# A change to a kernel

A Trainium2 kernel in raw Bass. Each change is traced through the code before it is run; then its result is given, and at the end why.

## The inputs

The reference program's inputs, by name, type and shape:

~~~text
L0_attn_x: float32 [4, 2048, 512]
L0_attn_input_weights: float32 [512, 512]
L0_attn_xis: float32 [512]
L0_attn_proj_matrix: float32 [512, 512]
L0_ffn_router_w: float32 [512, 64]
L0_ffn_gate_w: float32 [64, 512, 256]
L0_ffn_up_w: float32 [64, 512, 256]
L0_ffn_down_w: float32 [64, 256, 512]
L0_ffn_shared_gate_w: float32 [512, 256]
L0_ffn_shared_up_w: float32 [512, 256]
L0_ffn_shared_down_w: float32 [256, 512]
~~~

## The kernel

This version passes the check below. Parts that the changes do not touch are left out, as marked.

~~~python
from contextlib import ExitStack
import concourse.bass as bass
from concourse import mybir
ALU = mybir.AluOpType
ACT = mybir.ActivationFunctionType
F32 = mybir.dt.float32
F32R = mybir.dt.float32r
BF16 = mybir.dt.bfloat16
I32 = mybir.dt.int32
U32 = mybir.dt.uint32
AX_X = mybir.AxisListType.X
P = 128
H = 512
HB = H // P
TOKENS = 8192
GROUP = 512
J = GROUP // P
GROUPS = TOKENS // GROUP
E = 64
EG = 8
RG = E // EG
TOP_GROUPS = 4
K = 8
CAP = 256
CB = CAP // P
I = 256
IB = I // P
SCALE = 2.5
EPS = 1e-5
RSQRT_SEED = 0x5F3759DF
SLOTS = E * CAP
SPARE = CAP
ROW = H + E
GU = 2 * HB * I
DN = IB * H
OUTSIDE = 2 * SLOTS
SCATTER = 16 * J * K
class Turn:
    def __init__(self, i, b, odd=0):
        self.i, self.b, self.odd = i, b, odd
        self.n = 2 * i + b
        self.q = 2 * odd + b
    def next(self):
        return Turn(self.i, 1, self.odd) if self.b == 0 else Turn(self.i + 1, 0, 1 - self.odd)
    def prev(self):
        return Turn(self.i, 0, self.odd) if self.b == 1 else Turn(self.i - 1, 1, 1 - self.odd)
def turn(n):
    return Turn(n // 2, n % 2, n // 2 % 2)
def four(i, k):
    return Turn(i + k // 2, k % 2, 1 - k // 2)
def at_least(eng, sem, value):
    if not (isinstance(value, int) and value <= 0):
        eng.wait_ge(sem, value)
def build(nc, x, iw, xis, proj, router_w, gate_w, up_w, down_w, sgate_w, sup_w, sdown_w, out):
    with ExitStack() as ctx:
        def sb(name, shape, dt=F32):
            return ctx.enter_context(nc.sbuf_tensor(name, shape, dt))
        def ps(name, shape):
            return ctx.enter_context(nc.psum_tensor(name, shape, F32))
        def sem(name):
            return ctx.enter_context(nc.semaphore(name))
        rows = nc.dram_tensor("rows", [TOKENS + SPARE, ROW], F32).ap()
        slot_token = nc.dram_tensor("slot_token", [SLOTS, 1], F32).ap()
        ident = sb("ident", [P, P])
        fold = sb("fold", [P, E])
        before = sb("before", [P, P], BF16)
# ... lines 67 to 82 left out
        ab = sb("ab", [P, HB])
        ab2 = sb("ab2", [P, HB])
        corr = sb("corr", [P, HB])
        corr_r = sb("corr_r", [P, HB], F32R)
        corr3 = sb("corr3", [P, HB, 3])
        corr_row = sb("corr_row", [3, H], F32R)
        xbuf = [sb(f"xbuf{b}", [P, J, H]) for b in range(2)]
        xn = sb("xn", [P, J, H])
        xt_hi = [sb(f"xt_hi{b}", [P, HB, GROUP], F32R) for b in range(2)]
        xt_lo = [sb(f"xt_lo{b}", [P, HB, GROUP], F32R) for b in range(2)]
# ... lines 93 to 104 left out
        norm3 = sb("norm3", [P, J, 3])
        norm_row = [sb(f"norm_row{b}", [3, GROUP], F32R) for b in range(2)]
        feat = sb("feat", [P, 2, GROUP])
# ... lines 108 to 143 left out
        iw_raw = raw[1][:, 0:HB * H].rearrange("p (c d) -> p c d", c=HB)
# ... lines 145 to 153 left out
        ptr = ps("ptr", [P, 2, 512])
        pmm2 = ps("pmm", [P, 2, 512])
        pout2 = ps("pout", [P, 2, 512])
        pmm = [pmm2[:, b, :] for b in range(2)]
        pout = [pout2[:, b, :] for b in range(2)]
        plog = ps("plog", [P, 512])
        ppos = ps("ppos", [P, 512])
        ptr_e = ptr[:].rearrange("p a b -> p (a b)").rearrange("p (h c) -> p h c", h=HB)
        ident_made = sem("ident_made")
        consts_made = sem("consts_made")
        ab_made = sem("ab_made")
        iw_norm_made = sem("iw_norm_made")
        pool_step = sem("pool_step")
        xis_loaded = sem("xis_loaded")
        proj_loaded = sem("proj_loaded")
        iw_loaded = sem("iw_loaded")
        router_loaded = sem("router_loaded")
        table_made = sem("table_made")
        xis_turned = sem("xis_turned")
        proj_scaled = sem("proj_scaled")
        corr3_made = sem("corr3_made")
        corr_turned = sem("corr_turned")
        corr_row_made = sem("corr_row_made")
        ab2_exp = sem("ab2_exp")
        ab2_made = sem("ab2_made")
        router_hi_made = sem("router_hi_made")
        router_made = sem("router_made")
        shared_hi_made = sem("shared_hi_made")
        shared_lo_made = sem("shared_lo_made")
# ... lines 183 to 190 left out
        turned = sem("turned")
        xt_hi_made = sem("xt_hi_made")
        xt_lo_made = sem("xt_lo_made")
        norm_row_made = sem("norm_row_made")
        dot_done = sem("dot_done")
        exp_done = sem("exp_done")
# ... lines 197 to 212 left out
        chosen_made = sem("chosen_made")
# ... lines 214 to 246 left out
        def _(sp):
            def load_x(g):
                sp.dma_start(xbuf[g.b][:], x_groups[g.n]).then_inc(x_loaded[g.b], 16)
            def load_gate_up(b, gate, up):
                sp.dma_start(raw[b][:, 0:GU // 2].rearrange("p (c i) -> p c i", c=HB),
                             gate.rearrange("(c p) i -> p c i", p=P)).then_inc(gu_loaded[b], 16)
                sp.dma_start(raw[b][:, GU // 2:GU].rearrange("p (c i) -> p c i", c=HB),
                             up.rearrange("(c p) i -> p c i", p=P)).then_inc(gu_loaded[b], 16)
            def load_down(b, down):
                sp.dma_start(raw[b][:, GU:].rearrange("p (c h) -> p c h", c=IB),
                             down.rearrange("(c p) h -> p c h", p=P)).then_inc(dn_loaded[b], 16)
            def store_xn(g):
                sp.wait_ge(xn_made, g.n + 1)
                sp.dma_start(rows_groups[g.n][:, :, 0:H], xn[:]).then_inc(xn_stored, 16)
            def store_w(g):
                sp.wait_ge(w_made, g.n + 1)
                sp.dma_start(rows_groups[g.n][:, :, H:ROW], weight[:]).then_inc(w_stored, 16)
            def load_residual(g):
                for a in range(2):
                    at_least(sp, out_stored[a], 16 * g.n)
                    sp.dma_start(outs[a][:], x_halves[g.n, a]).then_inc(residual_loaded[a], 16)
            def store_out(g, a):
                sp.wait_ge(out_free, 2 + J * g.n + 2 * a + 2)
                sp.dma_start(out_halves[g.n, a], outs[a][:]).then_inc(out_stored[a], 16)
            def group(g, load=True, last=False):
                load_residual(g)
                if load:
                    load_x(Turn(g.i + 1, g.b))
                if not last:
                    store_xn(g.next())
                store_out(g, 0)
                if not last:
                    store_w(g.next())
                store_out(g, 1)
            sp.dma_start(xis_row[:], xis.rearrange("(c p) -> c p", p=P)).then_inc(xis_loaded, 16)
            sp.dma_start(xbuf[1][:], proj.rearrange("(c p) d -> p c d", p=P)).then_inc(proj_loaded, 16)
            sp.dma_start(iw_raw, iw.rearrange("(c p) d -> p c d", p=P)).then_inc(iw_loaded, 16)
            load_x(turn(0))
            sp.dma_start(router_raw, router_w.rearrange("(c p) e -> p c e", p=P)).then_inc(router_loaded, 16)
            load_gate_up(0, sgate_w, sup_w)
            load_down(0, sdown_w)
            sp.wait_ge(consts_made, 1)
            sp.dma_start(slot_token.rearrange("(e s) o -> e (s o)", s=CAP), no_token).then_inc(table_made, 16)
            for c in range(SPARE // P):
                at = slice(TOKENS + c * P, TOKENS + (c + 1) * P)
                sp.dma_start(rows[at, :], zeros).then_inc(table_made, 16)
                sp.dma_start(out[at, :], zeros[:, 0:H]).then_inc(table_made, 16)
            sp.wait_ge(turned, 2)
            load_x(turn(1))
            sp.wait_ge(turned, 4)
            load_gate_up(1, gate_w[1], up_w[1])
            load_down(1, down_w[1])
            store_xn(turn(0))
            sp.wait_ge(shared_lo_made, 2)
            load_gate_up(0, gate_w[0], up_w[0])
            load_down(0, down_w[0])
            sp.wait_ge(table_made, 16 * (1 + 2 * SPARE // P))
            store_w(turn(0))
            group(turn(0))
# ... lines 306 to 317 left out
            def refill(e):
                b = e.b
                sp.wait_ge(egu_hi_made, e.n - 1)
                sp.wait_ge(egu_lo_made, e.n - 1)
                load_gate_up(b, gate_w[e.n], up_w[e.n])
                sp.wait_ge(edn_hi_made, e.n - 1)
                sp.wait_ge(edn_lo_made, e.n - 1)
                load_down(b, down_w[e.n])
            with sp.Fori(1, E // 2) as i:
                for b in range(2):
                    refill(Turn(i, b))
        @block.scalar
        def _(act):
            copy = ACT.Copy
            def features(s, r, hi, scale=None):
                act.wait_ge(dot_done, HB * s + r + 1)
                at_least(act, feat_lo_made, HB * s + r - 1)
                act.activation(feat[:, r % 2], pmm[r % 2], ACT.Exp).then_inc(exp_done, 1)
                act.wait_ge(exp_done, HB * s + r + 1)
                if scale is None:
                    act.activation(hi[:, r, :], feat[:, r % 2], copy).then_inc(feat_hi_made, 1)
                else:
                    act.activation(hi[:, r, :], feat[:, r % 2], copy, scale=scale).then_inc(feat_hi_made, 1)
            def hidden(g, i):
                act.wait_ge(gate_done, IB * g.n + i + 1)
                at_least(act, hid_made, IB * g.n + i)
                act.activation(gate_t[:], pmm[0], ACT.Tanh, scale=0.5).then_inc(tanh_done, 1)
            def hidden_hi(g, i):
                act.wait_ge(hid_made, IB * g.n + i + 1)
                act.activation(shid_hi[:, i, :], hid[:], copy).then_inc(hid_hi_made, 1)
            def copy_logits(g):
                act.wait_ge(logits_t_done, g.n + 1)
                at_least(act, chosen_made, g.n)
                act.activation(logits_t, plog[:], copy).then_inc(logits_t_made, 1)
            def exp_logits(g):
                act.wait_ge(logits_done, g.n + 1)
                act.activation(expn[:].rearrange("p j e -> p (j e)"), plog[:, 0:J * E], ACT.Exp,
                               scale=-1.0).then_inc(expn_made, 1)
            def hi_half(n, half, dst, psum=ptr):
                act.wait_ge(turned, 2 * n + half + 1)
                act.activation(dst[:, 2 * half:2 * half + 2, :], psum[:], copy).then_inc(xt_hi_made, 1)
            def hi_norm(g):
                act.activation(norm_row[g.b][:], ppos[0:3, :], copy).then_inc(norm_row_made, 1)
            def group(g, last=False):
                nxt = g.next()
                for r in range(HB):
# ... lines 364 to 370 left out
                hidden_hi(g, 0)
                if not last:
                    copy_logits(nxt)
                if not last:
                    exp_logits(nxt)
                hidden(g, 1)
                hidden_hi(g, 1)
            act.wait_ge(ab_made, 1)
            act.activation(ab2[:], ab[:], ACT.Exp, scale=2.0).then_inc(ab2_exp, 1)
            act.wait_ge(proj_loaded, 16)
            for r in range(HB // 2):
                ins = act.activation(xbuf[1][:, r, :], xbuf[1][:, r, :], copy, scale=ab[:, r:r + 1])
            ins.then_inc(proj_scaled, 1)
            def square_sum(r):
                ins = act.activation(square[:] if r % 2 == 0 else gate_t[:], iw_raw[:, r, :], ACT.Square,
                                     accum_out=iw_norm[:, r:r + 1])
                if r >= 1:
                    ins.then_inc(iw_norm_made, 1)
                    act.wait_ge(iw_norm_made, r)
            hi_half(0, 0, proj_hi, ptr)
            act.wait_ge(iw_loaded, 16)
            square_sum(0)
            square_sum(1)
            hi_half(0, 1, proj_hi, pmm2)
            square_sum(2)
            square_sum(3)
            act.wait_ge(corr_turned, 1)
            act.activation(corr_row[:], ppos[0:3, :], copy).then_inc(corr_row_made, 1)
            for half in range(2):
                hi_half(1, half, xt_hi[1], (pout2, ptr)[half])
            hi_norm(turn(1))
            act.wait_ge(router_loaded, 16)
            act.activation(router[:, :, 0:E], router_raw, copy).then_inc(router_hi_made, 1)
            act.wait_ge(ab2_made, 1)
            features(0, 0, wt_hi, scale=ab2[:, 0:1])
            act.wait_ge(gu_loaded[0], 32)
            act.activation(sgu_hi[:], raw[0][:, 0:GU], copy).then_inc(shared_hi_made, 1)
            features(0, 1, wt_hi, scale=ab2[:, 1:2])
            features(0, 2, wt_hi, scale=ab2[:, 2:3])
# ... lines 410 to 415 left out
            act.wait_ge(dn_loaded[0], 16)
            act.activation(sdn_hi[:], raw[0][:, GU:], copy).then_inc(shared_hi_made, 1)
            group(turn(0))
            group(turn(1))
# ... lines 420 to 424 left out
            def gate_up_hi(e):
                act.wait_ge(gu_loaded[e.b], 32 * (e.i + (2 if e.b == 0 else 1)))
                act.activation(egu_hi[e.b], raw[e.b][:, 0:GU], copy).then_inc(egu_hi_made, 1)
            def down_hi(e):
                act.wait_ge(dn_loaded[e.b], 16 * (e.i + (2 if e.b == 0 else 1)))
                act.activation(edn_hi[e.b], raw[e.b][:, GU:], copy).then_inc(edn_hi_made, 1)
            def e_turned_hi(e):
                act.wait_ge(e_turned, e.n + 1)
                act.activation(xt_hi[e.b][:, :, 0:CAP], ptr_e, copy).then_inc(e_xt_hi_made, 1)
            def e_silu(e):
                act.wait_ge(e_gate_done, e.n + 1)
                at_least(act, e_hid_made, e.n)
                act.activation(gate_t[:], pmm[0], ACT.Silu).then_inc(silu_done, 1)
            def e_hidden_hi(e):
                act.wait_ge(e_hid_made, e.n + 1)
                act.activation(hid_hi[:, e.b].rearrange("p a b -> p (a b)"), hid[:], copy).then_inc(
                    e_hid_hi_made, 1)
            def e_out(e):
                act.wait_ge(slot_w_made, e.n + 1)
                at_least(act, added, 16 * CB * (e.n - 1))
                for c in range(CB):
                    act.wait_ge(down_done, CB * e.n + c + 1)
                    act.activation(outs[e.b][:, c], pout[c], copy, scale=slot_w[e.q][:, c:c + 1]).then_inc(
                        e_out_made, 1)
            def stage(e, next_rows=True, next_weights=True, out_prev=True):
                if next_rows:
                    e_turned_hi(e.next())
                if next_weights:
                    gate_up_hi(e.next())
                e_silu(e)
                down_hi(e)
                e_hidden_hi(e)
                if out_prev:
                    e_out(e.prev())
            act.wait_ge(dot_done, HB * (GROUPS + 1))
            gate_up_hi(turn(0))
            act.wait_ge(up_done, IB * GROUPS)
# ... lines 462 to 474 left out
        def _(dve):
            steps = [0]
            def step(ins, base=0, apart=False):
                ins.then_inc(vec_step, 1)
                steps[0] += 1
                dve.wait_ge(vec_step, base + steps[0])
                if apart:
                    dve.memset(wait_carrier[:], 0.0)
            def split_norm(norm, base=0):
                step(dve.tensor_copy(norm_r[:], norm[:]), base)
                dve.tensor_copy(norm3[:, :, 0:2], norm_r[:].bitcast(F32).unsqueeze(2).to_broadcast([P, J, 2]))
                dve.tensor_tensor(norm3[:, :, 2], norm[:], norm_r[:].bitcast(F32), ALU.subtract).then_inc(
                    norm3_made, 1)
            def lo_half(n, half, hi, lo, psum=ptr):
                dve.wait_ge(xt_hi_made, 2 * n + half + 1)
                at = slice(2 * half, 2 * half + 2)
                dve.tensor_tensor(lo[:, at, :], psum[:], hi[:, at, :].bitcast(F32), ALU.subtract).then_inc(
                    xt_lo_made, 1)
            def features_lo(s, r, hi, lo, scale=1.0):
                dve.wait_ge(feat_hi_made, HB * s + r + 1)
                if isinstance(scale, float):
                    ins = dve.tensor_tensor(lo[:, r, :], feat[:, r % 2], hi[:, r, :].bitcast(F32), ALU.subtract)
                else:
                    ins = dve.scalar_tensor_tensor(out=lo[:, r, :], in0=feat[:, r % 2], scalar=scale,
                                                   in1=hi[:, r, :].bitcast(F32), op0=ALU.mult,
                                                   op1=ALU.subtract)
                ins.then_inc(feat_lo_made, 1)
            def moments(g):
                dve.wait_ge(x_loaded[g.b], 16 * (g.i + 1))
                for j in range(J):
                    ins = dve.bn_stats(stats[:, j, :], xbuf[g.b][:, j, :])
                ins.then_inc(moments_made, 1)
            def deviations(g, base):
                dve.wait_ge(moments_made, g.n + 1)
                dve.memset(wait_carrier[:], 0.0)
                for j in range(J):
                    ins = dve.bn_aggr(mean_var[:, j, :], stats[:, j, :])
                step(ins, base)
                step(dve.tensor_scalar(var_eps[:], mean_var[:, :, 1], EPS, None, ALU.add), base)
                step(dve.tensor_scalar(rstd2[:].bitcast(I32), var_eps[:].bitcast(I32), 1, None,
                                       ALU.arith_shift_right), base)
                step(dve.tensor_scalar(rstd[:].bitcast(I32), rstd2[:].bitcast(I32), -1.0,
                                       float(RSQRT_SEED), ALU.mult, ALU.add), base)
                for _ in range(3):
                    step(dve.tensor_tensor(rstd2[:], rstd[:], rstd[:], ALU.mult), base)
                    step(dve.scalar_tensor_tensor(out=rstd2[:], in0=rstd2[:], scalar=-0.5, in1=var_eps[:],
                                                  op0=ALU.mult, op1=ALU.mult), base)
                    step(dve.scalar_tensor_tensor(out=rstd[:], in0=rstd2[:], scalar=1.5, in1=rstd[:],
                                                  op0=ALU.add, op1=ALU.mult), base)
            def normalise(g, base):
                dve.wait_ge(turned, 2 * (g.n + 2))
                at_least(dve, xn_stored, 16 * g.n)
                for j in range(J):
                    ins = dve.tensor_scalar(xn[:, j, :], xbuf[g.b][:, j, :], mean_var[:, j, 0:1],
                                            rstd[:, j:j + 1], ALU.subtract, ALU.mult)
                ins.then_inc(xn_made, 1)
                step(dve.tensor_tensor(rstd2[:], rstd[:], rstd[:], ALU.mult), base)
                step(dve.scalar_tensor_tensor(out=norm[:], in0=mean_var[:, :, 1], scalar=float(H),
                                              in1=rstd2[:], op0=ALU.mult, op1=ALU.mult), base)
                split_norm(norm, base)
            def scores(g, base):
                dve.wait_ge(expn_made, g.n + 1)
                step(dve.tensor_scalar(expn[:], expn[:], 1.0, None, ALU.add), base)
                step(dve.reciprocal(score[:], expn[:]), base)
            def best_in_group(base):
                step(dve.tensor_reduce(gmax[:], score[:].rearrange("p j (g e) -> p (j g) e", e=EG), AX_X,
                                       ALU.max), base)
            def rank_groups(base):
                other = gmax[:].unsqueeze(2).to_broadcast([P, J, RG, RG])
                own = gmax[:].unsqueeze(3).to_broadcast([P, J, RG, RG])
                dve.tensor_tensor(beats[:, :, :, 0:RG], other, own, ALU.is_gt)
                step(dve.tensor_tensor(beats[:, :, :, RG:], other, own, ALU.is_equal), base)
                step(dve.tensor_tensor(beats[:, :, :, RG:], beats[:, :, :, RG:],
                                       lower[:].unsqueeze(1).to_broadcast([P, J, RG, RG]), ALU.mult), base)
                step(dve.tensor_reduce(rank[:], beats[:].rearrange("p j g o -> p (j g) o"), AX_X, ALU.add), base)
            def choose(g, base):
                step(dve.scalar_tensor_tensor(
                    out=masked[:].rearrange("p j (g e) -> p (j g) e", e=EG),
                    in0=rank[:].unsqueeze(2).to_broadcast([P, J * RG, EG]), scalar=float(TOP_GROUPS),
                    in1=score[:].rearrange("p j (g e) -> p (j g) e", e=EG), op0=ALU.is_lt, op1=ALU.mult), base,
                    apart=True)
                for j in range(J):
                    ins = dve.max(top[:, j, :], masked[:, j, :])
                step(ins, base, apart=True)
                for j in range(J):
                    ins = dve.match_replace(taken[:, j, :], top[:, j, :], masked[:, j, :], -1.0)
                step(ins, base)
                dve.tensor_scalar(chosen[:], taken[:], 0.0, None, ALU.is_lt).then_inc(chosen_made, 1)
            def weigh(g, base, counted=False):
                step(dve.tensor_reduce(wsum[:], top[:], AX_X, ALU.add), base)
                step(dve.tensor_scalar(wsum[:], wsum[:], 1e-9, None, ALU.max), base)
                step(dve.reciprocal(wsum[:], wsum[:]), base)
                at_least(dve, w_stored, 16 * g.n)
                step(dve.scalar_tensor_tensor(out=weight[:], in0=taken[:], scalar=0.0, in1=masked[:],
                                              op0=ALU.is_lt, op1=ALU.mult), base)
                dve.scalar_tensor_tensor(out=weight[:], in0=weight[:], scalar=SCALE,
                                         in1=wsum[:].unsqueeze(2).to_broadcast([P, J, E]),
                                         op0=ALU.mult, op1=ALU.mult).then_inc(w_made, 1)
                if not counted:
                    count(base)
            def count(base):
                step(dve.tensor_reduce(nchosen[:], chosen[:].rearrange("p j e -> p e j"), AX_X, ALU.add), base)
            def place(g, base, psum=ppos[:, 0:J * E]):
                pos = psum.rearrange("p (j e) -> p j e", j=J)
                dve.wait_ge(pos_done, g.n + 1)
                dve.tensor_tensor(earlier[1 - g.b][:], earlier[g.b][:], nchosen[:], ALU.add)
                dve.scalar_tensor_tensor(out=masked[:], in0=pos, scalar=float(CAP), in1=chosen[:],
                                         op0=ALU.is_lt, op1=ALU.mult)
                step(dve.tensor_tensor(key[:], expert_base[:].unsqueeze(1).to_broadcast([P, J, E]), pos,
                                       ALU.subtract), base)
                step(dve.tensor_tensor(key[:], key[:], masked[:], ALU.mult), base, apart=True)
                for j in range(J):
                    ins = dve.max(key8[:, j, :], key[:, j, :])
                step(ins, base)
                at_least(dve, scattered[g.b], SCATTER * g.i)
                dve.tensor_scalar(slots[g.b][:], key8[:], -1.0, float(OUTSIDE), ALU.mult, ALU.add).then_inc(
                    slots_made, 1)
            def hidden(g, i, base):
                dve.wait_ge(tanh_done, IB * g.n + i + 1)
                step(dve.scalar_tensor_tensor(out=gate_a[:], in0=gate_t[:], scalar=1.0, in1=pmm[0],
                                              op0=ALU.add, op1=ALU.mult), base)
                dve.wait_ge(up_done, IB * g.n + i + 1)
                at_least(dve, hid_hi_made, IB * g.n + i)
                dve.scalar_tensor_tensor(out=hid[:], in0=gate_a[:], scalar=0.5, in1=pmm[1],
                                         op0=ALU.mult, op1=ALU.mult).then_inc(hid_made, 1)
            def hidden_lo(g, i):
                dve.wait_ge(hid_hi_made, IB * g.n + i + 1)
                dve.tensor_tensor(shid_lo[:, i, :], hid[:], shid_hi[:, i, :].bitcast(F32),
                                  ALU.subtract).then_inc(hid_lo_made, 1)
            def output(g, j):
                dve.wait_ge(out_done, J * g.n + j + 1)
                dve.wait_ge(residual_loaded[j // 2], 16 * (g.n + 1))
                tile = outs[j // 2][:, j % 2, :]
                dve.tensor_tensor(tile, pout[j % 2], tile, ALU.add).then_inc(out_free, 1)
            def group(g, base, before_last=False, last=False):
                nxt = g.next()
                features_lo(1 + g.n, 0, feat_hi, feat_lo)
# ... lines 612 to 623 left out
                outputs(g, base, before_last, last)
            def outputs(g, base, before_last=False, last=False):
                nxt = g.next()
                if not last:
                    scores(nxt, base)
                    best_in_group(base)
                    rank_groups(base)
                hidden(g, 1, base)
                if not last:
                    choose(nxt, base)
                hidden_lo(g, 1)
                if not last:
                    weigh(nxt, base)
                output(g, 0)
                if not last:
                    place(nxt, base)
                output(g, 1)
                if last:
                    gate_up_lo(turn(0))
                    dve.wait_ge(slot_rows_turned, 1)
                    dve.tensor_copy(slot_cols[:], plog[:, 0:P]).then_inc(slot_cols_made, 1)
                elif not before_last:
                    moments(Turn(g.i + 1, g.b))
                output(g, 2)
                if last:
                    gate_up_lo(turn(1))
                output(g, 3)
            def gate_up_lo(e):
                dve.wait_ge(egu_hi_made, e.n + 1)
                dve.tensor_tensor(egu_lo[e.b], raw[e.b][:, 0:GU], egu_hi[e.b].bitcast(F32),
                                  ALU.subtract).then_inc(egu_lo_made, 1)
            dve.memset(earlier[0][:], 0.0).then_inc(out_free, 2)
            dve.wait_ge(xis_turned, 1)
            dve.tensor_copy(ab[:], ppos[:, 0:HB]).then_inc(ab_made, 1)
            dve.wait_ge(ab_made, 1)
            step(dve.scalar_tensor_tensor(out=corr[:], in0=ab[:], scalar=-0.5, in1=ab[:], op0=ALU.mult,
                                          op1=ALU.mult))
            step(dve.tensor_copy(corr_r[:], corr[:]))
            dve.tensor_copy(corr3[:, :, 0], corr_r[:].bitcast(F32))
            dve.tensor_copy(corr3[:, :, 2], corr_r[:].bitcast(F32))
            dve.tensor_tensor(corr3[:, :, 1], corr[:], corr_r[:].bitcast(F32), ALU.subtract).then_inc(
                corr3_made, 1)
            dve.wait_ge(proj_loaded, 16)
            for r in range(HB // 2, HB):
                ins = dve.tensor_scalar(xbuf[1][:, r, :], xbuf[1][:, r, :], ab[:, r:r + 1], None, ALU.mult)
            ins.then_inc(proj_scaled, 1)
            dve.wait_ge(ab2_exp, 1)
            dve.tensor_scalar(ab2[:], ab2[:], 1.0 / H, None, ALU.mult).then_inc(ab2_made, 1)
            for half in range(2):
                lo_half(0, half, proj_hi, proj_lo, (ptr, pmm2)[half])
            dve.wait_ge(iw_norm_made, HB - 1)
            split_norm(iw_norm)
            for half in range(2):
                lo_half(1, half, xt_hi[1], xt_lo[1], (pout2, ptr)[half])
            moments(turn(0))
            dve.wait_ge(ab2_made, 1)
            features_lo(0, 0, wt_hi, wt_lo, scale=ab2[:, 0:1])
            deviations(turn(0), 0)
            features_lo(0, 1, wt_hi, wt_lo, scale=ab2[:, 1:2])
            normalise(turn(0), 0)
            dve.wait_ge(router_hi_made, 1)
            dve.tensor_tensor(router[:, :, E:], router_raw, router[:, :, 0:E].bitcast(F32),
                              ALU.subtract).then_inc(router_made, 1)
            moments(turn(1))
            features_lo(0, 2, wt_hi, wt_lo, scale=ab2[:, 2:3])
            for half in range(2):
                lo_half(2, half, xt_hi[0], xt_lo[0], (pout2, ptr)[half])
            features_lo(0, 3, wt_hi, wt_lo, scale=ab2[:, 3:4])
            deviations(turn(1), 0)
            dve.wait_ge(consts_made, 1)
            scores(turn(0), 0)
            def first_group(g, base):
                nxt = g.next()
                features_lo(1, 0, feat_hi, feat_lo)
                best_in_group(base)
                rank_groups(base)
                features_lo(1, 1, feat_hi, feat_lo)
                normalise(nxt, base)
                features_lo(1, 2, feat_hi, feat_lo)
                choose(g, base)
                features_lo(1, 3, feat_hi, feat_lo)
                lo_half(nxt.n + 2, 0, xt_hi[nxt.b], xt_lo[nxt.b])
                dve.wait_ge(chosen_made, 1)
                count(base)
                place(g, base, plog[:, J * E:])
                lo_half(nxt.n + 2, 1, xt_hi[nxt.b], xt_lo[nxt.b])
                hidden(g, 0, base)
                hidden_lo(g, 0)
                weigh(g, base, counted=True)
                outputs(g, base)
            start, per_group = steps[0], 35
            steps[0] = 0
            first_group(turn(0), start)
            start += steps[0] - per_group
            steps[0] = 0
            group(turn(1), start + per_group)
            with dve.Fori(1, GROUPS // 2 - 1) as i:
                for b in range(2):
# ... lines 722 to 728 left out
            def down_lo(e):
                dve.wait_ge(edn_hi_made, e.n + 1)
                dve.tensor_tensor(edn_lo[e.b], raw[e.b][:, GU:], edn_hi[e.b].bitcast(F32),
                                  ALU.subtract).then_inc(edn_lo_made, 1)
            def e_turned_lo(e):
                dve.wait_ge(e_xt_hi_made, e.n + 1)
                dve.tensor_tensor(xt_lo[e.b][:, :, 0:CAP], ptr_e, xt_hi[e.b][:, :, 0:CAP].bitcast(F32),
                                  ALU.subtract).then_inc(e_xt_lo_made, 1)
            def slot_weights(e):
                at_least(dve, e_out_made, CB * (e.n - 3))
                dve.tensor_copy(slot_w[e.q][:].unsqueeze(2), xe[e.b][:, :, bass.ds(H + e.n, 1)]).then_inc(
                    slot_w_made, 1)
            def e_hidden(e):
                dve.wait_ge(silu_done, e.n + 1)
                dve.wait_ge(e_up_done, e.n + 1)
                at_least(dve, e_hid_hi_made, e.n)
                at_least(dve, e_hid_lo_made, e.n)
                dve.tensor_tensor(hid[:], gate_t[:], pmm[1], ALU.mult).then_inc(e_hid_made, 1)
            def e_hidden_lo(e):
                dve.wait_ge(e_hid_hi_made, e.n + 1)
                dve.tensor_tensor(hid_lo[:, e.b].rearrange("p a b -> p (a b)"), hid[:],
                                  hid_hi[:, e.b].rearrange("p a b -> p (a b)").bitcast(F32),
                                  ALU.subtract).then_inc(e_hid_lo_made, 1)
            def stage(e, next_rows=True, next_weights=True):
                if next_rows:
                    e_turned_lo(e.next())
                    slot_weights(e.next())
                if next_weights:
                    gate_up_lo(e.next())
                e_hidden(e)
                down_lo(e)
                e_hidden_lo(e)
# ... lines 761 to 770 left out
        def _(pe):
            def products(psum, pairs, first=True, final=True):
                for n, (lh, ll, rh, rl) in enumerate(pairs):
                    pe.matmul(psum, lh, rh, start=first and n == 0, stop=False)
                    pe.matmul(psum, lh, rl, start=False, stop=False)
                    ins = pe.matmul(psum, ll, rh, start=False, stop=final and n == len(pairs) - 1)
                return ins
            def turn_half(n, src, half, small=None, psum=ptr, free=None):
                at_least(pe, xt_lo_made, 2 * n + half if free is None else free)
                for h in range(2):
                    for j in range(J):
                        at = (2 * half + h) * P
                        ins = pe.transpose(psum[:, h, j * P:(j + 1) * P], src[:, j, at:at + P], ident[:])
                if small is not None:
                    for j in range(J):
                        ins = pe.transpose(ppos[0:3, j * P:(j + 1) * P], small[:, j, :], ident[:])
                ins.then_inc(turned, 1)
            def dots(s, r, hi, lo, row):
                at = slice(r * P, (r + 1) * P)
                products(pmm[r % 2], [(proj_hi[:, d, at], proj_lo[:, d, at], hi[:, d, :], lo[:, d, :])
                                         for d in range(HB)], final=False)
                pe.matmul(pmm[r % 2], corr_row[:, at], row[:], start=False, stop=True).then_inc(dot_done, 1)
            def dense_dots(g):
                pe.wait_ge(xt_lo_made, 2 * (g.n + 2) + 2)
                pe.wait_ge(norm_row_made, g.n + 2)
                for r in range(HB):
                    if r < 2:
                        at_least(pe, hid_made, IB * g.n)
                    pe.wait_ge(exp_done, HB * (g.n + 1) + r - 1)
                    dots(1 + g.n, r, xt_hi[g.b], xt_lo[g.b], norm_row[g.b])
            def shared_products(g, i, m, blocks=range(HB)):
                if 0 not in blocks:
                    pass
                elif i == 0:
                    pe.wait_ge(exp_done, HB * (g.n + 2) - 1 + m)
                else:
                    pe.wait_ge(hid_made, IB * g.n + 1)
# ... lines 808 to 814 left out
            def logits(g):
                pe.wait_ge(xt_lo_made, 2 * (g.n + 2) + 2)
                at_least(pe, expn_made, g.n)
                for h in range(HB):
                    for part in (xt_hi, xt_lo):
                        ins = pe.matmul(plog[:], router[:, h, :], part[g.b][:, h, :],
                                        start=(h == 0 and part is xt_hi),
                                        stop=(h == HB - 1 and part is xt_lo))
                ins.then_inc(logits_t_done, 1)
            def fold_logits(g):
                pe.wait_ge(logits_t_made, g.n + 1)
                for j in range(J):
                    ins = pe.matmul(plog[:, j * E:(j + 1) * E], logits_t[:, j * P:(j + 1) * P], fold[:],
                                    start=True, stop=True)
                ins.then_inc(logits_done, 1)
            def positions(g, psum=ppos[:, 0:J * E]):
                pe.wait_ge(chosen_made, g.n + 1)
                pe.wait_ge(norm_row_made, g.n + 2)
                at_least(pe, slots_made, g.n)
                pos = psum.rearrange("p (j e) -> p j e", j=J)
                pe.matmul(pos, before[:], chosen[:], start=True, stop=False)
                for k in range(1, J):
                    pe.matmul(pos[:, k:, :], ones[:], chosen[:, 0:J - k, :], start=False, stop=False)
                pe.matmul(pos, ones[:], earlier[g.b][:].unsqueeze(1).to_broadcast([P, J, E]), start=False,
                          stop=True).then_inc(pos_done, 1)
            def attention(g, j):
                at = slice(j * P, (j + 1) * P)
                pe.wait_ge(feat_lo_made, HB * (g.n + 2))
                pe.wait_ge(out_free, J * g.n + j + 1)
                products(pout[j % 2], [(feat_hi[:, r, at], feat_lo[:, r, at], wt_hi[:, r, :], wt_lo[:, r, :])
                                          for r in range(HB)], final=False)
            def shared_down(g, j):
                at = slice(j * P, (j + 1) * P)
                pe.wait_ge(hid_lo_made, IB * (g.n + 1))
                products(pout[j % 2], [(shid_hi[:, i, at], shid_lo[:, i, at], sdn_hi[:, i * H:(i + 1) * H],
                                           sdn_lo[:, i * H:(i + 1) * H]) for i in range(IB)],
                         first=False).then_inc(out_done, 1)
            def output(g, j):
                attention(g, j)
                shared_down(g, j)
# ... lines 855 to 889 left out
            def last_group(g):
# ... lines 891 to 898 left out
                shared_down(g, 1)
                output(g, 2)
                pe.wait_ge(slot_rows_loaded, 16)
                pe.wait_ge(expn_made, GROUPS)
                pe.transpose(plog[:, 0:P], slot_rows, ident[:]).then_inc(slot_rows_turned, 1)
                output(g, 3)
            pe.wait_ge(ident_made, 1)
            pe.wait_ge(xis_loaded, 16)
            pe.transpose(ppos[:, 0:HB], xis_row[:], ident[0:HB, 0:HB]).then_inc(xis_turned, 1)
            pe.wait_ge(proj_scaled, 2)
            turn_half(0, xbuf[1], 0, free=0)
            turn_half(0, xbuf[1], 1, psum=pmm2, free=0)
            pe.wait_ge(corr3_made, 1)
            for r in range(HB):
                ins = pe.transpose(ppos[0:3, r * P:(r + 1) * P], corr3[:, r, :], ident[:])
            ins.then_inc(corr_turned, 1)
            pe.wait_ge(iw_loaded, 16)
            turn_half(1, iw_raw, 0, psum=pout2, free=0)
            pe.wait_ge(norm3_made, 1)
            pe.wait_ge(corr_row_made, 1)
            turn_half(1, iw_raw, 1, norm3, free=1)
            pe.wait_ge(xt_lo_made, 4)
            pe.wait_ge(norm_row_made, 1)
            for r in range(HB):
                if r >= 2:
                    pe.wait_ge(exp_done, r - 1)
                if r == HB - 1:
                    pe.wait_ge(xn_made, 1)
                    turn_half(2, xn, 0, psum=pout2, free=3)
                    pe.wait_ge(norm3_made, 2)
                    turn_half(2, xn, 1, norm3, free=4)
                dots(0, r, xt_hi[1], xt_lo[1], norm_row[1])
            pe.wait_ge(router_made, 1)
            logits(turn(0))
            pe.wait_ge(consts_made, 1)
# ... lines 934 to 941 left out
            def e_turn(e):
                pe.wait_ge(gathered[e.b], 16 * CB * (e.i + 1))
                at_least(pe, e_xt_lo_made, e.n)
                for h in range(HB):
                    for c in range(CB):
                        ins = pe.transpose(ptr_e[:, h, c * P:(c + 1) * P], xe[e.b][:, c, h * P:(h + 1) * P],
                                           ident[:])
                ins.then_inc(e_turned, 1)
            def e_gate_up(e, parts=(0, 1)):
                pe.wait_ge(e_xt_lo_made, e.n + 1)
                pe.wait_ge(egu_lo_made, e.n + 1)
                at_least(pe, e_hid_made, e.n)
                for m in parts:
                    for i in range(IB):
                        at = [slice(m * HB * I + h * I + i * P, m * HB * I + h * I + (i + 1) * P)
                              for h in range(HB)]
                        ins = products(pmm[m][:, i * CAP:(i + 1) * CAP], [
                            (egu_hi[e.b][:, at[h]], egu_lo[e.b][:, at[h]], xt_hi[e.b][:, h, 0:CAP],
                             xt_lo[e.b][:, h, 0:CAP]) for h in range(HB)])
                    ins.then_inc((e_gate_done, e_up_done)[m], 1)
            def e_down(e):
                pe.wait_ge(e_hid_lo_made, e.n + 1)
                pe.wait_ge(edn_lo_made, e.n + 1)
                for c in range(CB):
                    at_least(pe, e_out_made, CB * (e.n - 1) + c + 1)
                    at = slice(c * P, (c + 1) * P)
                    products(pout[c], [
                        (hid_hi[:, e.b, i, at], hid_lo[:, e.b, i, at], edn_hi[e.b][:, i * H:(i + 1) * H],
                         edn_lo[e.b][:, i * H:(i + 1) * H]) for i in range(IB)]).then_inc(down_done, 1)
# ... lines 971 to 993 left out
            def step(ins):
                ins.then_inc(pool_step, 1)
                steps[0] += 1
            def wait_apart(sem, value, sink=pool_sink):
                pool.wait_ge(sem, value)
                pool.tensor_tensor(sink[:], pool_carrier[:], pool_carrier[:], ALU.add)
# ... lines 1000 to 1044 left out
            def gather(e, copied):
                pool.tensor_copy(gidx[e.b][:], slot_cols[:, bass.ds(CB * e.n, CB)]).then_inc(idx_copied, 1)
                wait_apart(idx_copied, copied)
                for c in range(CB):
                    pool.indirect_dma_start(
                        out=xe[e.b][:, c, :], out_offset=None, in_=rows,
                        in_offset=bass.IndirectOffsetOnAxis(ap=gidx[e.b][:, c:c + 1], axis=0),
                        bounds_check=last_row, oob_is_err=True).then_inc(gathered[e.b], 16)
            def add_rows(e, copied):
                at_least(pool, added, 16 * CB * e.n)
                pool.wait_ge(e_out_made, CB * (e.n + 1))
                pool.tensor_copy(sidx[e.b][:], slot_cols[:, bass.ds(CB * e.n, CB)]).then_inc(idx_copied, 1)
                wait_apart(idx_copied, copied)
                for c in range(CB):
                    pool.indirect_dma_start(
                        out=out, out_offset=bass.IndirectOffsetOnAxis(ap=sidx[e.b][:, c:c + 1], axis=0),
                        in_=outs[e.b][:, c, :], in_offset=None, bounds_check=last_row,
                        oob_is_err=True, compute_op=ALU.add).then_inc(added, 16)
# ... lines 1063 to 1072 left out
            def stage(e):
                wait_apart(slot_w_made, e.n + 2, pool_sink2)
                nxt = e.next()
                gather(Turn(nxt.i + 1, nxt.b), GROUPS + 2 * e.n + 3)
                add_rows(e.prev(), GROUPS + 2 * e.n + 4)
# ... lines 1078 to 1083 left out
_INS = ['L0_attn_x', 'L0_attn_input_weights', 'L0_attn_xis', 'L0_attn_proj_matrix', 'L0_ffn_router_w',
        'L0_ffn_gate_w', 'L0_ffn_up_w', 'L0_ffn_down_w', 'L0_ffn_shared_gate_w', 'L0_ffn_shared_up_w',
        'L0_ffn_shared_down_w']
def kernel(**inputs):
# ... lines 1088 to 1093 left out
    for name in _INS:
        a = _np.ascontiguousarray(inputs[name])
        arrays[f"in_{name}_dram"] = a
        args.append(nc.dram_tensor(f"in_{name}_dram", a.shape, _mybir.dt.from_np(a.dtype), kind="ExternalInput").ap())
    args.append(nc.dram_tensor("out_0_dram", (TOKENS + SPARE, H), _mybir.dt.from_np(_np.dtype("float32")),
# ... lines 1099 to 1103 left out
~~~

## The check

Each version is built for the chip and then run in the instruction-level simulator with its race detector on. The run must end, and the outputs must be finite and agree with the reference within bounds. A version can fail by a data race, a semaphore race, a deadlock, NaN or inf, wrong values, a read of memory that it has not written, or a refusal by the build. The simulator fills memory that was never written with NaN and refuses most reads of bytes that still belong to an earlier tile.

## Change 1, to the kernel above

~~~diff
--- before.py
+++ after.py
@@ -163,6 +163,7 @@
         consts_made = sem("consts_made")
         ab_made = sem("ab_made")
         iw_norm_made = sem("iw_norm_made")
+        iw_norm_turned = sem("iw_norm_turned")
         pool_step = sem("pool_step")
         xis_loaded = sem("xis_loaded")
         proj_loaded = sem("proj_loaded")
@@ -170,7 +171,6 @@
         router_loaded = sem("router_loaded")
         table_made = sem("table_made")
         xis_turned = sem("xis_turned")
-        proj_scaled = sem("proj_scaled")
         corr3_made = sem("corr3_made")
         corr_turned = sem("corr_turned")
         corr_row_made = sem("corr_row_made")
@@ -332,7 +332,7 @@
             def features(s, r, hi, scale=None):
                 act.wait_ge(dot_done, HB * s + r + 1)
                 at_least(act, feat_lo_made, HB * s + r - 1)
-                act.activation(feat[:, r % 2], pmm[r % 2], ACT.Exp).then_inc(exp_done, 1)
+                act.activation(feat[:, r % 2], pmm[r % 2], ACT.Exp, scale=ab[:, r:r + 1]).then_inc(exp_done, 1)
                 act.wait_ge(exp_done, HB * s + r + 1)
                 if scale is None:
                     act.activation(hi[:, r, :], feat[:, r % 2], copy).then_inc(feat_hi_made, 1)
@@ -377,10 +377,6 @@
                 hidden_hi(g, 1)
             act.wait_ge(ab_made, 1)
             act.activation(ab2[:], ab[:], ACT.Exp, scale=2.0).then_inc(ab2_exp, 1)
-            act.wait_ge(proj_loaded, 16)
-            for r in range(HB // 2):
-                ins = act.activation(xbuf[1][:, r, :], xbuf[1][:, r, :], copy, scale=ab[:, r:r + 1])
-            ins.then_inc(proj_scaled, 1)
             def square_sum(r):
                 ins = act.activation(square[:] if r % 2 == 0 else gate_t[:], iw_raw[:, r, :], ACT.Square,
                                      accum_out=iw_norm[:, r:r + 1])
@@ -390,14 +386,14 @@
             hi_half(0, 0, proj_hi, ptr)
             act.wait_ge(iw_loaded, 16)
             square_sum(0)
-            square_sum(1)
             hi_half(0, 1, proj_hi, pmm2)
-            square_sum(2)
-            square_sum(3)
+            for half in range(2):
+                hi_half(1, half, xt_hi[1], (pout2, ptr)[half])
+            for r in range(1, HB):
+                square_sum(r)
             act.wait_ge(corr_turned, 1)
             act.activation(corr_row[:], ppos[0:3, :], copy).then_inc(corr_row_made, 1)
-            for half in range(2):
-                hi_half(1, half, xt_hi[1], (pout2, ptr)[half])
+            act.wait_ge(iw_norm_turned, 1)
             hi_norm(turn(1))
             act.wait_ge(router_loaded, 16)
             act.activation(router[:, :, 0:E], router_raw, copy).then_inc(router_hi_made, 1)
@@ -560,7 +556,7 @@
                     ins = dve.match_replace(taken[:, j, :], top[:, j, :], masked[:, j, :], -1.0)
                 step(ins, base)
                 dve.tensor_scalar(chosen[:], taken[:], 0.0, None, ALU.is_lt).then_inc(chosen_made, 1)
-            def weigh(g, base, counted=False):
+            def weigh(g, base):
                 step(dve.tensor_reduce(wsum[:], top[:], AX_X, ALU.add), base)
                 step(dve.tensor_scalar(wsum[:], wsum[:], 1e-9, None, ALU.max), base)
                 step(dve.reciprocal(wsum[:], wsum[:]), base)
@@ -570,9 +566,6 @@
                 dve.scalar_tensor_tensor(out=weight[:], in0=weight[:], scalar=SCALE,
                                          in1=wsum[:].unsqueeze(2).to_broadcast([P, J, E]),
                                          op0=ALU.mult, op1=ALU.mult).then_inc(w_made, 1)
-                if not counted:
-                    count(base)
-            def count(base):
                 step(dve.tensor_reduce(nchosen[:], chosen[:].rearrange("p j e -> p e j"), AX_X, ALU.add), base)
             def place(g, base, psum=ppos[:, 0:J * E]):
                 pos = psum.rearrange("p (j e) -> p j e", j=J)
@@ -656,30 +649,26 @@
             dve.wait_ge(xis_turned, 1)
             dve.tensor_copy(ab[:], ppos[:, 0:HB]).then_inc(ab_made, 1)
             dve.wait_ge(ab_made, 1)
-            step(dve.scalar_tensor_tensor(out=corr[:], in0=ab[:], scalar=-0.5, in1=ab[:], op0=ALU.mult,
-                                          op1=ALU.mult))
+            step(dve.tensor_scalar(corr[:], ab[:], -0.5, None, ALU.mult))
             step(dve.tensor_copy(corr_r[:], corr[:]))
             dve.tensor_copy(corr3[:, :, 0], corr_r[:].bitcast(F32))
             dve.tensor_copy(corr3[:, :, 2], corr_r[:].bitcast(F32))
             dve.tensor_tensor(corr3[:, :, 1], corr[:], corr_r[:].bitcast(F32), ALU.subtract).then_inc(
                 corr3_made, 1)
-            dve.wait_ge(proj_loaded, 16)
-            for r in range(HB // 2, HB):
-                ins = dve.tensor_scalar(xbuf[1][:, r, :], xbuf[1][:, r, :], ab[:, r:r + 1], None, ALU.mult)
-            ins.then_inc(proj_scaled, 1)
             dve.wait_ge(ab2_exp, 1)
             dve.tensor_scalar(ab2[:], ab2[:], 1.0 / H, None, ALU.mult).then_inc(ab2_made, 1)
             for half in range(2):
                 lo_half(0, half, proj_hi, proj_lo, (ptr, pmm2)[half])
+            for half in range(2):
+                lo_half(1, half, xt_hi[1], xt_lo[1], (pout2, ptr)[half])
             dve.wait_ge(iw_norm_made, HB - 1)
             split_norm(iw_norm)
-            for half in range(2):
-                lo_half(1, half, xt_hi[1], xt_lo[1], (pout2, ptr)[half])
             moments(turn(0))
             dve.wait_ge(ab2_made, 1)
             features_lo(0, 0, wt_hi, wt_lo, scale=ab2[:, 0:1])
             deviations(turn(0), 0)
             features_lo(0, 1, wt_hi, wt_lo, scale=ab2[:, 1:2])
+            dve.wait_ge(iw_norm_turned, 1)
             normalise(turn(0), 0)
             dve.wait_ge(router_hi_made, 1)
             dve.tensor_tensor(router[:, :, E:], router_raw, router[:, :, 0:E].bitcast(F32),
@@ -703,13 +692,11 @@
                 choose(g, base)
                 features_lo(1, 3, feat_hi, feat_lo)
                 lo_half(nxt.n + 2, 0, xt_hi[nxt.b], xt_lo[nxt.b])
-                dve.wait_ge(chosen_made, 1)
-                count(base)
+                weigh(g, base)
                 place(g, base, plog[:, J * E:])
                 lo_half(nxt.n + 2, 1, xt_hi[nxt.b], xt_lo[nxt.b])
                 hidden(g, 0, base)
                 hidden_lo(g, 0)
-                weigh(g, base, counted=True)
                 outputs(g, base)
             start, per_group = steps[0], 35
             steps[0] = 0
@@ -782,14 +769,22 @@
                         at = (2 * half + h) * P
                         ins = pe.transpose(psum[:, h, j * P:(j + 1) * P], src[:, j, at:at + P], ident[:])
                 if small is not None:
-                    for j in range(J):
-                        ins = pe.transpose(ppos[0:3, j * P:(j + 1) * P], small[:, j, :], ident[:])
+                    ins = turn_small(small)
                 ins.then_inc(turned, 1)
+            def turn_small(small):
+                for j in range(J):
+                    ins = pe.transpose(ppos[0:3, j * P:(j + 1) * P], small[:, j, :], ident[:])
+                return ins
             def dots(s, r, hi, lo, row):
+                projected(r, hi, lo)
+                less_norm(r, row)
+            def projected(r, hi, lo):
                 at = slice(r * P, (r + 1) * P)
                 products(pmm[r % 2], [(proj_hi[:, d, at], proj_lo[:, d, at], hi[:, d, :], lo[:, d, :])
                                          for d in range(HB)], final=False)
-                pe.matmul(pmm[r % 2], corr_row[:, at], row[:], start=False, stop=True).then_inc(dot_done, 1)
+            def less_norm(r, row):
+                pe.matmul(pmm[r % 2], corr_row[:, r * P:(r + 1) * P], row[:], start=False,
+                          stop=True).then_inc(dot_done, 1)
             def dense_dots(g):
                 pe.wait_ge(xt_lo_made, 2 * (g.n + 2) + 2)
                 pe.wait_ge(norm_row_made, g.n + 2)
@@ -905,7 +900,7 @@
             pe.wait_ge(ident_made, 1)
             pe.wait_ge(xis_loaded, 16)
             pe.transpose(ppos[:, 0:HB], xis_row[:], ident[0:HB, 0:HB]).then_inc(xis_turned, 1)
-            pe.wait_ge(proj_scaled, 2)
+            pe.wait_ge(proj_loaded, 16)
             turn_half(0, xbuf[1], 0, free=0)
             turn_half(0, xbuf[1], 1, psum=pmm2, free=0)
             pe.wait_ge(corr3_made, 1)
@@ -914,14 +909,18 @@
             ins.then_inc(corr_turned, 1)
             pe.wait_ge(iw_loaded, 16)
             turn_half(1, iw_raw, 0, psum=pout2, free=0)
+            turn_half(1, iw_raw, 1, free=1)
+            pe.wait_ge(xt_lo_made, 4)
+            projected(0, xt_hi[1], xt_lo[1])
             pe.wait_ge(norm3_made, 1)
             pe.wait_ge(corr_row_made, 1)
-            turn_half(1, iw_raw, 1, norm3, free=1)
-            pe.wait_ge(xt_lo_made, 4)
+            turn_small(norm3).then_inc(iw_norm_turned, 1)
+            projected(1, xt_hi[1], xt_lo[1])
             pe.wait_ge(norm_row_made, 1)
-            for r in range(HB):
-                if r >= 2:
-                    pe.wait_ge(exp_done, r - 1)
+            for r in range(2):
+                less_norm(r, norm_row[1])
+            for r in range(2, HB):
+                pe.wait_ge(exp_done, r - 1)
                 if r == HB - 1:
                     pe.wait_ge(xn_made, 1)
                     turn_half(2, xn, 0, psum=pout2, free=3)
~~~

### Trace

1. Hunks in order.
- Semaphores: `iw_norm_turned` is added and `proj_scaled` removed.
- ACT `features`: Exp takes `scale=ab[:, r:r + 1]`, touching `pmm[r % 2]`, `feat`, `ab`.
- ACT start: the `proj_loaded` wait and the in-place scaling of `xbuf[1]` go. The order becomes `square_sum(0)`, `hi_half(0, 1)`, both `hi_half(1, ..)`, `square_sum(1..3)`, and an `iw_norm_turned` wait precedes `hi_norm`.
- DVE `weigh`: `count` is merged in and the flag `counted` goes.
- DVE start: `corr` becomes `-0.5 * ab`, the scaling of `xbuf[1]` goes, `lo_half(1, ..)` moves before `split_norm(iw_norm)`, and an `iw_norm_turned` wait precedes `normalise`.
- `first_group`: `weigh` runs before `place`, and the `chosen_made` wait goes.
- PE: `turn_small`, `projected` and `less_norm` are split out.
- PE start: it waits `proj_loaded`. The second iw half is turned without `norm3`, so `turned` reaches 4 there, and `norm3` is turned later under `iw_norm_turned`.

2. Algebra. The old exponent is (ab·proj)·x − 0.5·ab²·norm. The new one is ab·(proj·x − 0.5·ab·norm), which is equal. Is `ab[p, r]` the right factor for output partition p of block r? `xis_row` holds "(c p) -> c p" and is transposed to [P, HB], so `ab[p, c]` is feature c·128+p. `dots` takes columns `r*P:(r+1)*P`, so partition p is feature r·128+p. The factor matches. ScalarE accepts a [128,1] pointer scale, as the Trainium skill says of ACTIVATE.

3. Who writes `ab` before ACT reads it? ACT itself waits `ab_made` 1 before `ab2`, ahead of every `features` call, and no printed line rewrites `ab`.

4. `proj` loads. PE now waits `proj_loaded` 16 and transposes `xbuf[1]` directly; no other reader is left. SP's `sp.wait_ge(turned, 2)` before `load_x(turn(1))` covers both proj transposes.

5. Counts of `turned`: proj halves 1 and 2, iw halves 3 and 4. `hi_half(1, 1, ..)` waits 4 and `normalise(turn(0))` waits 2·2 = 4. The xn halves bring 5 and 6, as before. `iw_norm_turned` has one increment, and its waits are for 1.

6. Start-up waits, as a deadlock question.
- PE: the second iw half waits `xt_lo_made` 1, then `projected(0)` waits 4.
- DVE gives 1 to 4 from its `lo_half` calls, which need `xt_hi_made` 1 to 4.
- ACT gives those from `hi_half` with `turned` 1 to 4 and `iw_loaded`. Nothing there needs `norm3`.
- Next, ACT runs squares 1..3, so `iw_norm_made` reaches 3 and DVE makes `norm3`. ACT then waits `corr_turned`, which PE issued earlier.
- PE passes `norm3_made` and `corr_row_made`, and `iw_norm_turned` releases ACT and DVE. There is no cycle.

7. PSUM at the start.
- `pmm2` held the second proj half; its readers are covered by `xt_lo_made` 4 before `projected(0)`.
- `projected(0)` and `projected(1)` stay open in two different banks, `pmm[0]` and `pmm[1]`, so neither start flag clears the other's bits.
- `turn_small` writes `ppos`, whose `corr_row` reader is covered by `corr_row_made`, and `hi_norm` reads it after `iw_norm_turned`.
- `normalise` rewrites `norm3` only after `iw_norm_turned`. These accesses are ordered.

8. `first_group`: is `nchosen` ready for `place`? `weigh` ends with the stepped reduce into `nchosen`, and `step` waits its completion. `chosen` was issued on DVE after `taken`. Several completed DVE steps, `wsum` among them, lie between its write and the reduce. `masked` is now read by `weigh` before `place` overwrites it, as in `outputs`. The number of steps is unchanged, since one `count` per group remains.

9. Removed ordering: what did `turned` 4 mean to others? SP has, untouched:
`sp.wait_ge(turned, 4)` then `load_gate_up(1, gate_w[1], up_w[1])`.
That call writes `raw[1][:, 0:GU // 2]` and `raw[1][:, GU // 2:GU]`, with GU = 2·4·256 = 2048, so columns 0 to 2047. `iw_raw = raw[1][:, 0:HB * H]` is columns 0 to 4·512 − 1 = 2047. The ranges are identical.

10. Readers of `iw_raw`: PE's two `turn_half(1, ..)` calls, which `turned` 4 covers, and ACT's `square_sum(r)` through `iw_raw[:, r, :]`.
In the old code the fourth `turned` increment sat on the last `norm3` transpose. That came after PE's `norm3_made` 1, DVE's `iw_norm_made` 3, and so after all four squares. The chain protected the load.

11. In the new code `turn_half(1, iw_raw, 1, free=1)` needs neither `norm3` nor the squares. ACT is now in this order: `square_sum(0)`, `hi_half(0, 1, ..)`, `hi_half(1, 0, ..)`, `hi_half(1, 1, ..)` and then `square_sum(1)`, `(2)`, `(3)`. The last `hi_half` itself waits `turned` 4. So squares 1, 2 and 3 start only after the very value that releases SP's load.

12. Could another SP wait hold the load? Before it SP waits `consts_made` 1, `turned` 2 and `turned` 4. None depends on the squares, and `iw_norm_made` is waited only by ACT itself and by DVE. ACT's reads carry no wait on `gu_loaded[1]`. Hence the DMA writes to `raw[1]` columns 512 to 2047 and ACT's reads of those columns (r = 1, 2, 3) are unordered both ways. ACT and SP, which issues the load, run independently; the Trainium skill's architecture page says that the engines synchronise only through semaphores.

13. Consequence: if gate weights land first, `iw_norm` sums wrong squares and feeds `wt_hi`. The values would be finite, but the unordered pair exists on every schedule, so the race detector meets it first.

14. Remaining places: `square` and `gate_t` alternate under the same `iw_norm_made` self-waits. `less_norm` for r = 0, 1 follows `norm_row_made` 1, and blocks 2 and 3 wait `exp_done` 1 and 2. No further fault was found there.

15. Weighing: the algebra, counts, banks and start-up waits close. Steps 9 to 12 leave `load_gate_up(1, ..)` racing with `square_sum(1..3)` on `iw_raw`, because `turned` 4 no longer implies the squares are done. The forecast is a data race, with wrong values only as its possible result.

Verdict before the run: it fails with a data race (chance of passing: 4 in 100).

### Result

The version failed with a data race.

~~~text
RaceCondition: Single-core race (core 0)
WRITE(raw1) without proper synchronization with prior op READ(raw1) which is Activation instruction #3, but this WRITE is only synchronized with Activation instructions through #2. The current op is SDMA packets on HWDGE queue of SP (qSPDynamicHW) engines 0,1,2,3,4,5,6,7,8,9,10,11,12,13,14,15 (#14 on engine 0).
Prior Instruction I-271 : ACT Activation wait:S[iw_loaded]>=16 out=[dt.float32@hid_set:[[512, 128], [1, 512]], dt.float32@iw_norm_set:[[4, 128], [1, 1]]] in=[dt.float32@raw1_set:[[3072, 128], [1, 512]], 0, 1, 0] func=ActivationFunctionType.Square 
Current Instruction I-69 :  SP DMACopy wait:S[turned]>=4 out=[dt.float32@raw1_set:[[3072, 128], [256, 4], [1, 256]]] in=[dt.float32@in_L0_ffn_gate_w_dram_set+131072:[[256, 128], [32768, 4], [1, 256]]] queue=qSPDynamicHW mode=Copy oob_is_err=True cce_op=AluOpType.bypass single_packet=False ant_dge_precooked=True  update:S[gu_loaded1]+=16
~~~

## Trying a fix

Steps 9 to 12 found this race, but name only squares 1 to 3. I-271, ACT #3, is `square_sum(0)`: `turned` 4 needs `xt_lo_made` 1, hence ACT only through #2, `hi_half(0, 0, ..)`. I-69, the gate load, must wait for all four squares: `iw_norm_made` 3.

~~~diff
--- before.py
+++ after.py
@@ -295,4 +295,5 @@
             load_x(turn(1))
             sp.wait_ge(turned, 4)
+            sp.wait_ge(iw_norm_made, HB - 1)
             load_gate_up(1, gate_w[1], up_w[1])
             load_down(1, down_w[1])
~~~

`iw_norm_made` ends at 3, raised by squares 1 to 3, and square 0 precedes them on ACT, so the wait covers all four reads; `turned` 4 still covers the transposes. The squares need only loads that SP issued earlier, so no cycle appears. `store_xn` stands behind the new wait on SP, but its own `xn_made` wait already implies `iw_norm_made` 3, and its waiters come after. A second fault hidden in the new `norm3` order or a left-out line is the remaining risk. Chance of passing: 89 in 100.

The patched version passed the check.

The run confirms that waiting for the third `iw_norm_made` increment closes the race, and that the later `store_xn` brings no deadlock; the patched version was not run on a chip. The patch cures the fault and keeps the earlier transposes. The try's sentence that I-69 must wait for all four squares is too strong: the gate load writes columns 0 to 1023, so of the squares it needs 0 and 1 alone, yet it now waits for squares 2 and 3 too. The up load, columns 1024 to 2047, is the one that needs those two.

## Why change 1 failed

The rule comes from the message: a write over bytes that another engine's earlier read still needs must have waits that prove that read done. `square_sum(0)` raises no semaphore, so in the patch a later square's increment on ACT's strict FIFO queue vouches for it. In the passing kernel the fourth `turned` increment did so through `norm3`.

The values on a chip could be wrong: the Trainium skill says engines synchronise only through semaphores, so weights may land under squares 0 to 3 and spoil `iw_norm` (not run).

The trace in hindsight. The forecast was right. Steps 9 to 12 decided it, and they hold. The omission is in steps 12 and 15, which list only `square_sum(1..3)`; `square_sum(0)` is equally unordered and is the read that the message reports. Step 13's wrong `iw_norm` values remain not run. The patched version keeps the algebra, counts and bank use that steps 2 to 8 closed, and the simulator raised no objection there.

To carry over. When an increment is moved earlier or split off from work it used to follow, list every wait on that semaphore and check which other engines' reads and writes it was silently covering, including those that raise no semaphore of their own.
